# A change to a kernel

A Trainium2 kernel in raw Bass. Each change is traced through the code before it is run; then its result is given, and at the end why.

## The inputs

The reference program's inputs, by name, type and shape:

~~~text
x: float32 [2, 512, 144]
cond_1152: float32 [2, 144]
L0_cond_W_qkv: float32 [144, 432]
L0_cond_b_qkv: float32 [432]
L0_cond_W_proj: float32 [144, 144]
L0_cond_b_proj: float32 [144]
L0_cond_W_fc1: float32 [144, 576]
L0_cond_b_fc1: float32 [576]
L0_cond_W_fc2: float32 [576, 144]
L0_cond_b_fc2: float32 [144]
L0_cond_W_ada: float32 [144, 864]
L0_cond_b_ada: float32 [864]
L1_cond_qkv_w: float32 [144, 432]
L1_cond_qkv_b: float32 [432]
L1_cond_proj_w: float32 [144, 144]
L1_cond_proj_b: float32 [144]
L1_cond_fc1_w: float32 [144, 576]
L1_cond_fc1_b: float32 [576]
L1_cond_fc2_w: float32 [576, 144]
L1_cond_fc2_b: float32 [144]
L1_cond_ada_w: float32 [144, 864]
L1_cond_ada_b: float32 [864]
L2_cond_P: float32 [144, 64]
L2_cond_W: float32 [2016, 144]
L2_cond_b: float32 [2016]
L3_cond_w_adaln: float32 [144, 864]
L3_cond_b_adaln: float32 [864]
L3_cond_w_qkv: float32 [144, 432]
L3_cond_b_qkv: float32 [432]
L3_cond_w_proj: float32 [144, 144]
L3_cond_b_proj: float32 [144]
L3_cond_w_gate: float32 [144, 4]
L3_cond_w1: float32 [4, 144, 576]
L3_cond_b1: float32 [4, 576]
L3_cond_w2: float32 [4, 576, 144]
L3_cond_b2: float32 [4, 144]
~~~

## The kernel

This version passes the check below. Parts that the changes do not touch are left out, as marked.

~~~python
from contextlib import ExitStack
import concourse.bass as bass
from concourse import mybir
from concourse.alu_op_type import AluOpType as ALU
F32 = mybir.dt.float32
F32R = mybir.dt.float32r
ACT = mybir.ActivationFunctionType
AX = mybir.AxisListType
RED = bass.bass_isa.ReduceOp
B, L, C = 2, 512, 144
T = B * L // 128
H, D = 16, 9
FF = 4 * C
E = 4
NL = 3
TAIL = C - 128
ROT = 64
GR = 4
NG = H // GR
# ... lines 20 to 22 left out
COLS = [W1C + FF, W1C + FF, W1C + E * FF + E]
GC = W1C + E * FF
NSQ = 16
TAYLOR = 12
EXPM_BANK = 5
MASKS_ON_ACT = 3
SCORES_AFTER = 6
UNITS = 4 * B * NG
def unit_of(v):
    return divmod(v, 4) if 0 <= v < UNITS else None
ROW_PERIOD, ROW_AT, DOTS_AT, UPDATE_AT = 4, 2, 3, 5
ROWS_IN_ATTENTION = (8 * 16 - UPDATE_AT - 1) // ROW_PERIOD + 1
FIRST_ROWS = ROT - ROWS_IN_ATTENTION - 2 * T
HEADS_ROW = ROT - 2 * T
def row_steps(n, m, at=ROW_AT):
    step, off = divmod(m - at, ROW_PERIOD)
    return [FIRST_ROWS + step] if n == 0 and off == 0 and 0 <= step < ROWS_IN_ATTENTION else []
def expm_steps(j):
    each = -(-(TAYLOR + NSQ) // (T + 1))
    return range(each * j, min(each * (j + 1), TAYLOR + NSQ))
def build(nc, t, out):
    with ExitStack() as ctx:
        def sb(name, shape, dt=F32):
            return ctx.enter_context(nc.sbuf_tensor(name, shape, dt))
        def sem(name):
            return ctx.enter_context(nc.semaphore(name))
        psum = ctx.enter_context(nc.psum_tensor("psum", [128, 8, 512], F32))
# ... lines 50 to 63 left out
        Vh = ws[:, 0:4096].rearrange("p (t h d) -> p t h d", t=T, h=H)
# ... lines 65 to 71 left out
        G = sb("G", [128, B, 5, 512])
        Gf = G[:].rearrange("p b m q -> p (b m q)")
        adaA = [Gf[:, 2368 * s:2368 * s + 1184] for s in range(2)]
        adaB = [Gf[0:17, 2368 * s + 1184:2368 * s + 2368] for s in range(2)]
        skA, skB = ws[:, 0:4096], ws[0:17, 4096:8192]
        hq = Gf[:, 0:T * 3 * C].rearrange("p (t c) -> p t c", t=T)
        prod = [ws[:, k * H * H * D:(k + 1) * H * H * D] for k in range(3)]
        hden = ws[:, 6912:6912 + T * H].rearrange("p (t h) -> p t h", t=T)
        hmax = ws[:, 7040:7040 + 2 * H].rearrange("p (t h) -> p t h", t=2)
# ... lines 81 to 93 left out
        srepB = sb("srepB", [17, B, 128])
# ... lines 95 to 101 left out
        sgn = sb("sgn", [ROT, ROT])
        thr = sb("thr", [128, NSQ])
        eye2 = sb("eye2", [128, 2 * ROT])
        skew = sb("skew", [128, ROT])
        skp = sb("skp", [128, 2, ROT])
        n1 = sb("n1", [128, 2])
        sq = sb("sq", [128, 3, NSQ])
        Rm = sb("Rm", [128, 2, ROT])
        Rk = sb("Rk", [128, 2, ROT])
        QA = sb("QA", [128, 2, C])
        vrow = sb("vrow", [128, C])
        vsq = sb("vsq", [128, C])
        qs = sb("qs", [128, 8])
# ... lines 115 to 122 left out
        hS = tBf.rearrange("p (n h k) -> p n h k", n=4, h=H)
# ... lines 124 to 132 left out
        den = sb("den", [128, T])
        filled = [sem(f"bank{k}_filled") for k in range(8)]
        drained = [sem(f"bank{k}_drained") for k in range(8)]
        const_in = sem("const_in")
        ada_in = [sem(f"ada{n}_in") for n in range(NL)]
# ... lines 138 to 162 left out
        dots_done = sem("dots_done")
        reflector_done = sem("reflector_done")
        basis_updated = sem("basis_updated")
        var_done = sem("var_done")
        rstd_done = sem("rstd_done")
        kept_done = sem("kept_done")
        ut_done = sem("ut_done")
# ... lines 170 to 175 stand in the diff
        head_norm = sem("head_norm")
        lg_ready = sem("lg_ready")
        stored = sem("stored")
        dve_step = sem("dve_step")
        pool_step = sem("pool_step")
        ada_h = [t[f"ada{n}"] for n in range(NL)]
        block = ctx.enter_context(nc.Block())
        use = {}
        uses = [0] * 8
        def full(eng, job):
            k, n = use[job]
            eng.wait_ge(filled[k], n)
            return psum[:, k, :]
# ... lines 189 to 197 left out
        @block.tensor
        def _(pe):
            def claim(job, k):
                if uses[k]:
                    pe.wait_ge(drained[k], uses[k])
                uses[k] += 1
                use[job] = (k, uses[k])
# ... lines 205 to 220 stand in the diff
                    pe.matmul(o[:, 0:2 * C], srepA[:, b, :], adaA[n % 2][:, 896:1184], start=True, stop=False)
                    tail_mm(o[:, 0:2 * C], srepB[:, b, :], adaB[n % 2][:, 896:1184]).then_inc(filled[6], 1)
            def generators(part):
                if part == 0:
                    pe.wait_ge(skew_in, 32)
                    claim("skew", 5)
                o = psum[:, 5, :]
                for j in range(ROT // 8 * part, ROT // 8 * (part + 1)):
                    pe.matmul(o[0:ROT, 2 * j:2 * j + 2], skA[:, j * ROT:(j + 1) * ROT], cA[:, 3, :], start=True, stop=False)
                    last = tail_mm(o[0:ROT, 2 * j:2 * j + 2], skB[:, j * ROT:(j + 1) * ROT], cB[:, 3, :])
                if part == 7:
                    last.then_inc(filled[5], 1)
            def exponential(k):
                if k == 0:
                    pe.wait_ge(rm_init, 1)
                o = claim(("expm", k), EXPM_BANK)
                if k:
                    evacuated(pe, ("expm", k - 1))
                for b in range(B):
                    rows = slice(64 * b, 64 * b + 64)
                    for s in range(2):
                        left = skp[rows, s, :] if k < TAYLOR else Rm[rows, 1 - s, :]
                        last = pe.matmul(o[rows, s * ROT:(s + 1) * ROT], left, Rm[rows, s, :], start=True, stop=True)
                last.then_inc(filled[EXPM_BANK], 1)
            def reflect_row(i):
                if i:
                    pe.wait_ge(basis_updated, i)
                o = claim(("house", i), 7)
                pe.matmul(o[:, 0:C - i], ident[0:ROT, i:i + 1].broadcast_to([ROT, 128]), QA[0:ROT, 0, i:C],
                          start=True, stop=True).then_inc(filled[7], 1)
            def subspace_map():
                pe.wait_ge(basis_updated, ROT)
                o = claim("UT", 6)
                pe.transpose(o[0:ROT, 0:64], QA[64:128, 0, 0:ROT], ident[64:128, 64:128])
                pe.transpose(o[0:ROT, 64:C], QA[0:80, 1, 0:ROT], ident[0:80, 0:80]).then_inc(filled[6], 1)
                pe.wait_ge(ut_done, 1)
                pe.wait_ge(rm_less_one, 1)
                o = claim("RU", 6)
                for b in range(B):
                    rows = slice(64 * b, 64 * b + 64)
                    last = pe.matmul(o[rows, 0:C], Rm[rows, 1, :], UTx[rows, 0:C], start=True, stop=True)
                last.then_inc(filled[6], 1)
                evacuated(pe, "RU")
                for b in range(B):
                    o = claim(("MA", b), 6)
                    rows = slice(64 * b, 64 * b + 64)
                    pe.matmul(o[:, 0:C], UTx[rows, 0:128], RU[rows, :], start=True, stop=True)
                    pe.matmul(o[0:96, C:2 * C], UTx[rows, 128:224], RU[rows, :], start=True, stop=True).then_inc(filled[6], 1)
            pe.wait_ge(const_in, 16 * 7)
            pe.wait_ge(silu_done, 1)
            def to_features(s):
                for half in range(2):
                    pe.wait_ge(xe_dup, 2 * (2 * s + half + 1))
                    o = claim(("tA", s, half), 2 * half)
                    for j in range(4):
                        last = pe.transpose(o[:, j * 128:(j + 1) * 128], xe[:, 4 * half + j, 0:128], ident[:])
                    last.then_inc(filled[2 * half], 1)
                    o = claim(("tB", s, half), 2 * half + 1)
                    for j in range(4):
                        last = pe.transpose(o[0:96, j * 128:(j + 1) * 128], xe[:, 4 * half + j, 128:224], ident[:])
                    last.then_inc(filled[2 * half + 1], 1)
            for i in range(FIRST_ROWS):
                if i == 0:
                    pe.wait_ge(basis_in, 16)
                    pe.wait_ge(const_in, 16 * 7)
# ... lines 286 to 302 stand in the diff
            def token_major(name, s, wa, wb, width, banks):
                for pair in range(T // 2):
                    if pair % 2 == 0:
                        ready(s, pair // 2)
                    k = banks[pair % len(banks)]
                    o = claim((*name, pair), k)
                    for j in range(2):
                        tok = slice((2 * pair + j) * 128, (2 * pair + j + 1) * 128)
                        pe.matmul(o[:, j * width:(j + 1) * width], tA[:, tok], wa(pair // 2), start=True, stop=False)
                        last = tail_mm(o[:, j * width:(j + 1) * width], tB[:, tok], wb(pair // 2))
                    last.then_inc(filled[k], 1)
            def st_mm(n, i, kb, half):
                if kb == 0 and half == 0:
                    evacuated(pe, ("mt", n, i))
                claim(("st", n, i, kb, half), 2 * half)
                for s in range(2):
                    last = pe.matmul(psum[:, 2 * half + s, :], km[:, i % 3, 2 * s + half, kb * 128:(kb + 1) * 128],
                                     q2[:, i % 2, :], start=True, stop=True)
                last.then_inc(filled[2 * half], 1)
            def pv_mm(n, i, kb):
                if kb == 0:
                    claim(("pv", n, i), 6)
# ... lines 325 to 327 left out
                for c in range(GR):
                    pr, s = c % 2, c // 2
                    last = pe.matmul(psum[32 * c:32 * c + 32, 6, :], Vh[:, (i // NG) * 4 + kb, (i % NG) * GR + c, :],
                                     Pb[:, (unit + pr) % 4, s, :], start=(kb == 0), stop=(kb == 3))
                if kb == 3:
                    last.then_inc(filled[6], 1)
            def mx_mm(n, i, qt, j):
                for c in ((0, 2, 1, 3)[j],):
                    k = 4 + j % 2
                    o = claim(("mx", n, i, qt, c), k)
                    pe.matmul(o, q1[:, i % 2, qt * 128:(qt + 1) * 128], km[:, i % 3, c, :],
                              start=True, stop=True).then_inc(filled[k], 1)
                    for step in row_steps(n, (i * 4 + qt) * 4 + j):
                        reflect_row(step)
            def mt_mm(n, i):
                pe.wait_ge(mt_done, 2 * (n // 2 * 8 + i + 1))
                o = claim(("mt", n, i), 7)
                for qt in range(4):
                    last = pe.transpose(o[:, qt * 128:(qt + 1) * 128], mt[:, i % 2, qt * 128:(qt + 1) * 128], ident[:])
                last.then_inc(filled[7], 1)
            def ot_mm(n, i):
                evacuated(pe, ("pv", n, i))
                o = claim(("ot", n, i), 7)
                for qt in range(4):
                    last = pe.transpose(o[:, qt * 128:(qt + 1) * 128], oT[:, i % 2, qt * 128:(qt + 1) * 128], ident[:])
                last.then_inc(filled[7], 1)
            def hidden(n, e, b, s):
                ready(s, b)
                for m, (c0, w) in enumerate(MC):
                    k = m % 4
                    o = claim(("f1", n, e, b, m), k)
                    c = W1C + e * FF + c0
                    pe.matmul(o[0:w, :], WAs[n][:, c:c + w], tA[:, b * L:(b + 1) * L], start=True, stop=False)
                    tail_mm(o[0:w, :], WBs[n][:, c:c + w], tB[:, b * L:(b + 1) * L]).then_inc(filled[k], 1)
            def back(n, e, b):
                for m in range(1, 5):
                    evacuated(pe, ("f1", n, e, b, m))
                for pair in range(2):
                    k = 4 + (2 * b + pair) % 4
                    o = claim(("f2", n, e, 2 * b + pair), k)
                    for j in range(2):
                        tok = slice((2 * pair + j) * 128, (2 * pair + j + 1) * 128)
                        for m, (c0, w) in enumerate(MC):
                            w += m == 4
                            last = pe.matmul(o[:, j * C:(j + 1) * C], G[0:w, b, m, tok], W2s[n][0:w, e, m, :],
                                             start=(m == 0), stop=(m == 4))
                    last.then_inc(filled[k], 1)
            def qk_mm(n, s, i, part):
                b, g = divmod(i, NG)
                o = claim(("qk", n, i, part), 7)
                c = (QC, KC)[part] + g * 128
                pe.matmul(o, WAs[n][:, c:c + 128], tA[:, b * L:(b + 1) * L], start=True, stop=False)
                tail_mm(o, WBs[n][:, c:c + 128], tB[:, b * L:(b + 1) * L]).then_inc(filled[7], 1)
            def attention_mm(n, s):
# ... lines 382 to 388 left out
                for u in range(UNITS + SCORES_AFTER + 2):
                    g, part = divmod(u, 4)
                    maxima, scores, values = unit_of(u), unit_of(u - SCORES_AFTER), unit_of(u - SCORES_AFTER - 1)
                    if maxima and part == 0:
# ... lines 393 to 395 left out
                    for half in range(2):
# ... lines 397 to 400 left out
                        if half == 0:
                            if values:
                                pv_mm(n, *values)
                            if part == 0 and 0 <= g - 3 < B * NG:
                                ot_mm(n, g - 3)
                        elif part == 0 and 0 <= g - 1 < B * NG:
                            mt_mm(n, g - 1)
                        elif part in (1, 2) and g + 1 < B * NG:
                            qk_mm(n, s, g + 1, part == 1)
# ... lines 410 to 412 left out
            for n in range(NL):
# ... lines 414 to 418 left out
                if n == 1:
                    for j in range(T):
                        b, v = divmod(j, 4)
                        if v == 0:
                            ready(s, b)
                        o = claim(("hqkv", j), j)
                        tok = slice(j * 128, (j + 1) * 128)
                        pe.matmul(o[:, 0:3 * C], tA[:, tok], WAs[n][:, 0:3 * C], start=True, stop=False)
# ... lines 427 to 436 stand in the diff
                to_features(s + 1)
                token_major(("proj", n), s + 1, lambda b, n=n: WAs[n][:, PC:PC + C], lambda b, n=n: WBs[n][:, PC:PC + C], C, [4, 5, 6, 7])
                to_features(s + 2)
                if n == NL - 1:
                    o = claim("logits", 7)
                    for tt in range(T):
                        ready(s + 2, tt // 4)
                        tok = slice(tt * 128, (tt + 1) * 128)
                        pe.matmul(o[:, tt * E:(tt + 1) * E], tA[:, tok], WAs[n][:, GC:GC + E], start=True, stop=False)
                        last = tail_mm(o[:, tt * E:(tt + 1) * E], tB[:, tok], WBs[n][:, GC:GC + E])
                    last.then_inc(filled[7], 1)
# ... lines 448 to 461 left out
        def _(sp):
# ... lines 463 to 466 left out
            def vectors(n):
                sp.dma_start(adaA[n % 2], ada_h[n][0:128, :]).then_inc(ada_in[n], 16)
                sp.dma_start(adaB[n % 2], ada_h[n][128:145, :]).then_inc(ada_in[n], 16)
# ... lines 470 to 486 left out
            for b in range(B):
                evacuated(sp, ("gate", 0, b))
# ... lines 489 to 502 left out
        def _(dve):
            steps = [0]
            def then(ins):
                steps[0] += 1
                ins.then_inc(dve_step, 1)
                dve.wait_ge(dve_step, steps[0])
# ... lines 509 to 520 left out
            dve.tensor_scalar(cA[:, 2, :], cA[:, 1, :], 1.0, None, ALU.add)
            then(dve.tensor_scalar(cB[:, 2, :], cB[:, 1, :], 1.0, None, ALU.add))
            dve.reciprocal(cA[:, 2, :], cA[:, 2, :])
            then(dve.reciprocal(cB[:, 2, :], cB[:, 2, :]))
            dve.tensor_tensor(cA[:, 3, :], cA[:, 0, :], cA[:, 2, :], ALU.mult)
            then(dve.tensor_tensor(cB[:, 2, :], cB[:, 0, :], cB[:, 2, :], ALU.mult))
            then(dve.tensor_scalar(cB[:, 3, :], cB[:, 2, :], silu_fix[:, 0:1], silu_fix[:, 1:2], ALU.mult, ALU.add))
            dve.tensor_copy(srepA[:], cA[:, 3, :].unsqueeze(2).broadcast_to([128, B, 128]))
            dve.tensor_copy(srepB[:], cB[:, 3, :].unsqueeze(2).broadcast_to([17, B, 128])).then_inc(silu_done, 1)
            def ada_vectors(n):
                v = full(dve, ("ada", n))[:, 0:16].rearrange("p (k a b) -> p k a b", k=4, a=2)
                for kind in range(4):
                    dve.tensor_scalar(mod[:, n, kind, 0, :], v[:, kind, 0, :], float(kind % 2), None, ALU.add)
                    ins = dve.tensor_scalar(mod[0:96, n, kind, 1, :], v[0:96, kind, 1, :], float(kind % 2), None, ALU.add)
                ins.then_inc(empty(("ada", n)), 1)
            def gate_vectors(n):
                for b in range(B):
                    o = full(dve, ("gate", n, b))
                    dve.tensor_copy(gates[:, n, b, :], o[:, 0:2 * C]).then_inc(empty(("gate", n, b)), 1)
            def generators():
                dve.wait_ge(sgn_in, 32)
                o = full(dve, "skew")
                for b in range(B):
                    ins = dve.tensor_tensor(skew[64 * b:64 * b + 64, :], o[0:ROT, b:2 * ROT:2], sgn[:], ALU.mult)
                ins.then_inc(empty("skew"), 1)
                evacuated(dve, "skew")
                dve.tensor_reduce(n1[:, 0:1], skew[:], AX.X, ALU.add, apply_absolute_value=True).then_inc(rowsum, 1)
            def exponential_start():
                dve.wait_ge(norm_max, 1)
                then(dve.tensor_tensor(sq[:, 0], n1[:, 1:2].broadcast_to([128, NSQ]), thr[:], ALU.is_gt))
                dve.tensor_scalar(sq[:, 1], sq[:, 0], -1.0, 1.0, ALU.mult, ALU.add)
                then(dve.tensor_scalar(sq[:, 2], sq[:, 0], -0.5, 1.0, ALU.mult, ALU.add))
                w = NSQ
                while w > 1:
                    w //= 2
                    then(dve.tensor_tensor(sq[:, 2, 0:w], sq[:, 2, 0:w], sq[:, 2, w:2 * w], ALU.mult))
                then(dve.tensor_scalar(skp[:, 1, :], skew[:], sq[:, 2, 0:1], None, ALU.mult))
                dve.tensor_scalar(skp[:, 0, :], skp[:, 1, :], -1.0, None, ALU.mult)
                dve.tensor_copy(Rm_flat, eye2[:]).then_inc(rm_init, 1)
            def exponential(k):
                job = ("expm", k)
                if k >= TAYLOR:
                    sk = k - TAYLOR
                    if k == TAYLOR:
                        evacuated(dve, ("expm", k - 1))
                    dve.tensor_scalar(Rk_flat, Rm_flat, sq[:, 1, sk:sk + 1], None, ALU.mult).then_inc(kept_done, 1)
                o = full(dve, job)[:, 0:2 * ROT]
                if k < TAYLOR:
                    dve.scalar_tensor_tensor(Rm_flat, o, 1.0 / (TAYLOR - k), eye2[:], ALU.mult, ALU.add).then_inc(empty(job), 1)
                else:
                    dve.wait_ge(kept_done, sk + 1)
                    dve.scalar_tensor_tensor(Rm_flat, o, sq[:, 0, sk:sk + 1], Rk_flat, ALU.mult, ALU.add).then_inc(empty(job), 1)
                if k >= TAYLOR:
                    evacuated(dve, job)
            def exponential_end():
                dve.tensor_tensor(Rm_flat, Rm_flat, eye2[:], ALU.subtract).then_inc(rm_less_one, 1)
            def reflect_dots(i):
                dve.wait_ge(vrow_ready, i + 1)
                if i:
                    dve.wait_ge(basis_updated, i)
                for c in range(2):
                    ins = dve.tensor_tensor_reduce(out=junk[:, c, i:C], in0=QA[:, c, i:C], in1=vrow[:, i:C], scale=1.0,
                                                   scalar=0.0, op0=ALU.mult, op1=ALU.add, accum_out=dots[:, c:c + 1])
                ins.then_inc(dots_done, 1)
# ... lines 585 to 590 stand in the diff
                for c in range(2):
                    ins = dve.scalar_tensor_tensor(QA[:, c, i:C], vrow[:, i:C], ucol[:, c:c + 1], QA[:, c, i:C], ALU.mult, ALU.add)
                ins.then_inc(basis_updated, 1)
            def subspace_map():
                o = full(dve, "UT")
                dve.tensor_copy(UTx[0:64, 0:C], o[0:ROT, 0:C])
                dve.tensor_copy(UTx[64:128, 0:C], o[0:ROT, 0:C]).then_inc(empty("UT"), 1)
# ... lines 598 to 603 left out
                for b in range(B):
# ... lines 605 to 610 left out
                    dve.tensor_tensor(MB[64:96, b, :], MBf[64:96, b, :], MB[64:96, b, :].bitcast(F32), ALU.subtract).then_inc(m_done, 1)
            norms = [0]
            def layernorm(s):
                for tt in range(T):
                    ins = dve.bn_stats(stats[:, tt, :], x[:, tt, :])
                then(ins)
                for tt in range(T):
                    ins = dve.bn_aggr(mv[:, tt, :], stats[:, tt, :])
                then(ins)
                dve.tensor_scalar(vare[:], mv[:, :, 1], EPS, None, ALU.add).then_inc(var_done, 1)
                norms[0] += 1
                dve.wait_ge(rstd_done, norms[0])
                for tt in range(T):
                    dve.tensor_scalar(xe[:, tt, 0:C], x[:, tt, :], mv[:, tt, 0:1], rstd[:, tt:tt + 1],
                                      ALU.subtract, ALU.mult).then_inc(xe_nat, 1)
            def mains(s, n, kind):
                for half in range(2):
# ... lines 628 to 630 left out
                    if kind is None:
                        ins = dve.tensor_copy(dst, o)
                    else:
                        ins = dve.tensor_scalar(dst, o, mod[:, n, kind + 1, 0, half:half + 1],
                                                mod[:, n, kind, 0, half:half + 1], ALU.mult, ALU.add)
                    ins.then_inc(empty(job), 1)
            def low_tail_weights(n):
                dve.wait_ge(raw_in[n], 16)
                dve.wait_ge(wb_high, n + 1)
                dve.tensor_tensor(WBs[n][64:96, 0:COLS[n]], raws[n][64:96, 0:COLS[n]],
                                  WBs[n][64:96, 0:COLS[n]].bitcast(F32), ALU.subtract).then_inc(wb_done, 1)
            for i in range(FIRST_ROWS):
# ... lines 643 to 663 stand in the diff
            dve.memset(G[64:65, :, 4, :], 1.0).then_inc(preset, 1)
            sent = [0]
            def gated(name, n, which):
                for pair in range(T // 2):
                    job = (*name, pair)
                    o = full(dve, job)
                    if sent[0] >= 4:
                        dve.wait_ge(x_done, sent[0] - 3)
                    gt = gates[:, n, pair // 2, which * C:(which + 1) * C].unsqueeze(1).broadcast_to([128, 2, C])
                    dve.tensor_tensor(tmp[:, sent[0] % 4, :].rearrange("p (j c) -> p j c", j=2),
                                      o[:, 0:2 * C].rearrange("p (j c) -> p j c", j=2), gt, ALU.mult).then_inc(empty(job), 1)
                    sent[0] += 1
            def normalised(n, i):
# ... lines 677 to 679 left out
                then(dve.reciprocal(rden[:], o[:, D::32]))
                heads = o.rearrange("p (q c d) -> p q c d", q=4, c=GR)
                dst = xe[:, 4 * b:4 * b + 4, g * GR * D:(g + 1) * GR * D].rearrange("p q (c d) -> p q c d", c=GR)
                rd = rden[:].rearrange("p (q c) -> p q c", q=4)
                for qt in range(4):
                    ins = dve.tensor_tensor(dst[:, qt], heads[:, qt, :, 0:D], rd[:, qt].unsqueeze(2).broadcast_to([128, GR, D]), ALU.mult)
                ins.then_inc(empty(job), 1)
            def split(n, i, part):
                job = ("qk", n, i, part)
                o = full(dve, job)
                unit = n // 2 * 8 + i
                dve.wait_ge(hi_done, 2 * unit + 2 - part)
                if part == 1 and unit:
                    dve.wait_ge(km_act, MASKS_ON_ACT * unit)
                    dve.wait_ge(km_pool, (GR - MASKS_ON_ACT) * unit)
                dve.scalar_tensor_tensor(k_tmp[:] if part else q1[:, i % 2, :], hi_tmp[:, part, :].bitcast(F32),
                                         neg_lo[:, part:part + 1], o, ALU.mult, ALU.add).then_inc(empty(job), 1)
            def attention(n):
                split(n, 0, 1)
                split(n, 0, 0)
                for u in range(UNITS + SCORES_AFTER + 2):
                    g, part = divmod(u, 4)
                    maxima = unit_of(u)
                    for j, c in enumerate((0, 2, 1, 3)):
                        if maxima:
                            job = ("mx", n, g, part, c)
                            o = full(dve, job)
                            dve.tensor_reduce(nmx[:, g % 2, part * 4 + c:part * 4 + c + 1], o, AX.X, ALU.max,
                                              negate=True).then_inc(empty(job), 1)
                            for step in row_steps(n, 4 * u + j, DOTS_AT):
                                reflect_dots(step)
                            for step in row_steps(n, 4 * u + j, UPDATE_AT):
                                reflect_update(step)
                        if j == 0 and part in (2, 3) and g + 1 < B * NG:
                            split(n, g + 1, part == 2)
                        if j == 1 and part == 0 and 0 <= g - 3 < B * NG:
                            normalised(n, g - 3)
                    if part == 0 and 0 <= g - 1 < B * NG:
                        job = ("mt", n, g - 1)
                        o = full(dve, job)
                        dve.tensor_tensor(q2[:, (g - 1) % 2, :], q1[:, (g - 1) % 2, :].bitcast(F32), o, ALU.add).then_inc(empty(job), 1)
                normalised(n, B * NG - 1)
# ... lines 722 to 760 stand in the diff
                for b in range(B):
                    dst = xe[:, 4 * b:4 * b + 4, 0:C]
                    for u in range(4):
                        for hh in range(4):
                            fr, to = slice(32 * u, 32 * u + 32), slice(32 * hh, 32 * hh + 32)
                            src = hO[fr, 4 * b:4 * b + 4, :].rearrange("p v (g h d) -> p h g v d", h=4, d=D)[:, hh]
                            rd = hden[fr, 4 * b:4 * b + 4, :].rearrange("p v (g h) -> p h g v", h=4)[:, hh]
                            d = dst[to, :, 4 * u * D:4 * (u + 1) * D].rearrange("p g (v d) -> p g v d", v=4)
                            ins = dve.tensor_tensor(d, src, rd.unsqueeze(3).broadcast_to([32, 4, 4, D]), ALU.mult)
# ... lines 770 to 773 left out
            for n in range(NL):
# ... lines 775 to 791 left out
                else:
# ... lines 793 to 795 left out
                    then(dve.tensor_reduce(m1[:], lg[:], AX.X, ALU.max))
                    other = lg[:].unsqueeze(2).broadcast_to([128, T, E, E])
                    own = lg[:].unsqueeze(3).broadcast_to([128, T, E, E])
                    dve.tensor_tensor(ahead, other, own, ALU.is_gt)
                    then(dve.tensor_tensor(tied, other, own, ALU.is_equal))
                    then(dve.tensor_tensor(tied, tied, tri[:].unsqueeze(1).broadcast_to([128, T, E, E]), ALU.mult))
                    then(dve.tensor_tensor(ahead, ahead, tied, ALU.add))
                    then(dve.tensor_reduce(cnt[:, 0], ahead, AX.X, ALU.add))
                    then(dve.tensor_scalar(cnt[:, 0], cnt[:, 0], 1.5, None, ALU.is_lt))
                    dve.tensor_tensor(cw[:], lg[:], m1[:].unsqueeze(2).broadcast_to([128, T, E]), ALU.subtract).then_inc(lg_ready, 1)
                    dve.wait_ge(lg_exp, 1)
                    then(dve.tensor_tensor(cw[:], cnt[:, 1], cnt[:, 0], ALU.mult))
                    then(dve.tensor_reduce(den[:], cw[:], AX.X, ALU.add))
                    then(dve.reciprocal(den[:], den[:]))
                    then(dve.tensor_tensor(cw[:], cw[:], den[:].unsqueeze(2).broadcast_to([128, T, E]), ALU.mult))
                    for e in range(E):
                        for pair in range(T // 2):
                            job = ("f2", n, e, pair)
                            o = full(dve, job)
                            for j in range(2):
                                tt = 2 * pair + j
                                if e == 0:
                                    ins = dve.tensor_scalar(acc[:, tt, :], o[:, j * C:(j + 1) * C], cw[:, tt, e:e + 1], None, ALU.mult)
                                else:
                                    ins = dve.scalar_tensor_tensor(acc[:, tt, :], o[:, j * C:(j + 1) * C], cw[:, tt, e:e + 1],
                                                                   acc[:, tt, :], ALU.mult, ALU.add)
                            ins.then_inc(empty(job), 1)
                            evacuated(dve, job)
                            if e == E - 1:
                                gt = gates[:, n, pair // 2, C:2 * C].unsqueeze(1).broadcast_to([128, 2, C])
                                xs, ac = x[:, 2 * pair:2 * pair + 2, :], acc[:, 2 * pair:2 * pair + 2, :]
                                then(dve.tensor_tensor(ac, ac, gt, ALU.mult))
                                dve.tensor_tensor(xs, xs, ac, ALU.add).then_inc(x_final, 1)
                if n == 1:
# ... lines 830 to 833 left out
                    for pair in range(T // 2):
# ... lines 835 to 837 left out
                        ins = dve.tensor_tensor(xs, xs, o[:, 0:2 * C], ALU.add).then_inc(empty(job), 1)
                    evacuated(dve, job)
        @block.scalar
        def _(act):
# ... lines 842 to 844 left out
            def reflect_row(i):
# ... lines 846 to 849 left out
                act.activation(vrow[:, i:C], o[:, 0:C - i], ACT.Copy).then_inc(vrow_ready, 1)
                act.activation(vsq[:, i:C], o[:, 0:C - i], ACT.Square, bias=tiny[:], accum_out=qs[:, 0:1]).then_inc(empty(job), 1)
            def tails(s, n, kind):
                for half in range(2):
                    job = ("tB", s, half)
                    o = full(act, job)
                    for dst, rows in ((tB, slice(0, 96)), (tBf, slice(32, 64))):
                        d, r = by_quarters(dst[rows, half * L:(half + 1) * L], s), in_order(o[rows, :], s)
                        if kind is None:
                            ins = act.activation(d, r, ACT.Copy)
                        else:
                            ins = act.activation(d, r, ACT.Identity, scale=mod[rows, n, kind + 1, 1, half:half + 1],
                                                 bias=mod[rows, n, kind, 1, half:half + 1])
                    ins.then_inc(empty(job), 1)
            def out_copy(n, i):
                job = ("pv", n, i)
                act.activation(oT[:, i % 2, :], full(act, job), ACT.Copy).then_inc(empty(job), 1)
            def high(n, i, part):
                job = ("qk", n, i, part)
                o = full(act, job)
                if i:
                    evacuated(act, ("qk", n, i - 1, part))
                act.activation(hi_tmp[:, part, :], o, ACT.Copy).then_inc(hi_done, 1)
# ... lines 873 to 876 left out
            def attention(n):
# ... lines 878 to 885 left out
                for u in range(UNITS + SCORES_AFTER + 2):
                    g, part = divmod(u, 4)
                    scores = unit_of(u - SCORES_AFTER)
                    for pr in range(2):
                        if scores:
# ... lines 891 to 893 left out
                            act.activation(Pb[:, buf], psum[:, 2 * pr:2 * pr + 2, :], ACT.Exp,
                                           scale=float(D) ** -0.5).then_inc(empty(job), 1)
# ... lines 896 to 898 left out
                        if pr == 0 and part == 2 and g + 1 < B * NG:
                            masks(n, g + 1)
                    if part == 2 and 0 <= (u - 10) // 4 < B * NG:
                        out_copy(n, (u - 10) // 4)
                    if part in (1, 2) and g + 1 < B * NG:
                        high(n, g + 1, part == 1)
            def heads():
# ... lines 906 to 908 left out
                reflect_row(HEADS_ROW)
                for j in range(T):
                    act.wait_ge(hs_done, j + 1)
                    act.activation(hS[:, j % 4], hS[:, j % 4], ACT.Exp, scale=float(D) ** -0.5).then_inc(hp_done, 1)
                    for i in (HEADS_ROW + 2 * j + 1, HEADS_ROW + 2 * j + 2):
                        if i < ROT:
# ... lines 915 to 919 left out
            for i in range(FIRST_ROWS):
                reflect_row(i)
                if i == 3:
                    evacuated(act, ("ada", 0))
# ... lines 924 to 927 left out
            for n in range(NL):
                s = [0, 3, 7][n]
                if n:
                    evacuated(act, ("ada", n))
# ... lines 932 to 953 left out
        def _(pool):
            raised = {}
            def signal(ins, s):
                raised[s.name] = raised.get(s.name, 0) + 1
                ins.then_inc(s, 1)
                pool.wait_ge(s, raised[s.name])
            halves = [0]
            def tail_copies(half, job=None):
# ... lines 962 to 969 left out
                for k in range(1, 3):
                    at = 128 + 32 * k
                    signal(pool.tensor_copy(rows[:, :, at:at + TAIL], rows[:, :, 128:C]), xe_dup)
            def tail_lows(s):
                for half in range(2):
                    evacuated(pool, ("tB", s, half))
                    cols = slice(half * L, (half + 1) * L)
                    signal(pool.tensor_tensor(tB[32:64, cols], tBf[32:64, cols], tB[32:64, cols].bitcast(F32),
                                       ALU.subtract), tB_done)
            def add_to_x(name):
                for pair in range(T // 2):
                    evacuated(pool, (*name, pair))
                    xs = x[:, 2 * pair:2 * pair + 2, :].rearrange("p t c -> p (t c)")
                    signal(pool.tensor_tensor(xs, xs, tmp[:, pair % 4, :], ALU.add), x_done)
            def max_rows(n, i):
# ... lines 985 to 987 left out
                signal(pool.tensor_copy(mhi[:, i % 2, :], m), pool_step)
                signal(pool.tensor_copy(mt[:, i % 2, 27::32], mhi[:, i % 2, :].bitcast(F32)), mt_done)
                signal(pool.tensor_tensor(mt[:, i % 2, 28::32], m, mhi[:, i % 2, :].bitcast(F32), ALU.subtract), mt_done)
            norms = [0]
            def rstds():
                norms[0] += 1
                pool.wait_ge(var_done, norms[0])
                signal(pool.tensor_tensor(rstd[:], vare[:], power[:, 0:T], ALU.pow), rstd_done)
            def masks(n, i):
# ... lines 997 to 1000 left out
                for c in range(MASKS_ON_ACT, GR):
                    signal(pool.tensor_scalar(km[:, i % 3, c, :], k_tmp[:], neg_lo[:, 2 + c:3 + c], None, ALU.mult), km_pool)
            def attention(n):
                masks(n, 0)
                for u in range(UNITS + 1):
                    g, part = divmod(u, 4)
                    if part == 0 and g:
                        max_rows(n, g - 1)
                    if part == 2 and g + 1 < B * NG:
                        masks(n, g + 1)
                    for m in range(4):
                        for step in row_steps(n, 4 * u + m, DOTS_AT):
                            reflector(step)
                    if u == 28:
                        tail_copies(0, ("ot", n, 3))
                tail_copies(1, ("ot", n, 7))
            def heads():
                def products(j, half):
# ... lines 1019 to 1025 stand in the diff
                    signal(pool.tensor_tensor(pj, q[:, hh].unsqueeze(2).broadcast_to([128, H // 2, H, D]),
                                              k.unsqueeze(1).broadcast_to([128, H // 2, H, D]), ALU.mult), hprod_done)
                for j in range(2):
                    products(j, 0)
                    products(j, 1)
                for j in range(T):
                    reflector(HEADS_ROW + 2 * j)
                    if j + 2 < T:
                        products(j + 2, 0)
                    reflector(HEADS_ROW + 2 * j + 1)
                    if j + 2 < T:
                        products(j + 2, 1)
# ... lines 1038 to 1044 stand in the diff
                    pool.wait_ge(basis_updated, i)
# ... lines 1046 to 1055 stand in the diff
                    rstds()
                    for half in range(2):
                        tail_copies(half)
                if i == 4:
                    tail_lows(0)
                if i == 12:
                    pool.wait_ge(rowsum, 1)
                    signal(pool.partition_all_reduce(n1[:, 1:2], n1[:, 0:1], 128, RED.max), norm_max)
# ... lines 1064 to 1086 left out
def constants():
# ... lines 1088 to 1091 left out
    neg_lo[:, 0] = np.where((r >= D) & (r < 2 * D), -1, 0)
    neg_lo[:, 1] = np.where((r >= 2 * D) & (r < 3 * D), -1, 0)
# ... lines 1094 to 1098 left out
    tri = np.broadcast_to(np.tril(np.ones((E, E), np.float32), -1), (128, E, E))
    thr = np.broadcast_to(2.0 ** np.arange(NSQ, dtype=np.float32), (128, NSQ))
    sgn = np.triu(np.ones((ROT, ROT), np.float32), 1) - np.tril(np.ones((ROT, ROT), np.float32), -1)
    eye2 = np.tile(np.eye(ROT, dtype=np.float32), (2, 2))
    return {"ident": ident, "neg_lo": neg_lo, "silu_fix": silu_fix, "tri": tri, "thr": thr, "sgn": sgn, "eye2": eye2}
def lay_out(v):
# ... lines 1105 to 1124 left out
    def qkv(w):
        q, k, vv = (w[:, j * C:(j + 1) * C].reshape(-1, H, D) for j in range(3))
        oq = np.zeros((w.shape[0], H, 32), np.float32)
        ok = np.zeros((w.shape[0], H, 32), np.float32)
        for j in range(3):
            oq[:, :, j * D:(j + 1) * D] = q
            ok[:, :, j * D:(j + 1) * D] = k
        ok[C, :, 27:29] = 1
        ov = np.zeros((w.shape[0], H, D + 1), np.float32)
        ov[:, :, :D] = vv
        ov[C, :, D] = 1
# ... lines 1136 to 1149 left out
    for n, ((wq, bq, wp, bp, wa, ba), (w1, b1, w2, b2)) in enumerate(zip(names, ffs)):
# ... lines 1151 to 1165 left out
        a[f"ada{n}"] = np.concatenate([cols_tail3(six[k]) for k in (0, 1, 3, 4)] + [six[2], six[5]], 1)
    iu, ju = np.triu_indices(ROT, 1)
    sk = np.zeros((145, ROT, ROT), np.float32)
# ... lines 1169 to 1173 left out
    aug[:ROT] = f["L2_cond_P"].T
    aug[ROT:ROT + C] = np.eye(C, dtype=np.float32)
    a["aug"] = aug.reshape(2, 128, C).transpose(1, 0, 2)
    return {k: np.ascontiguousarray(z) for k, z in a.items()}
def kernel(**inputs):
# ... lines 1179 to 1182 left out
    t = {k: nc.dram_tensor(f"in_{k}", z.shape, F32, kind="ExternalInput").ap() for k, z in arrays.items()}
    out = nc.dram_tensor("x_out", (B * L, C), F32, kind="ExternalOutput").ap()
# ... lines 1185 to 1187 left out
~~~

## The check

Each version is built for the chip and then run in the instruction-level simulator with its race detector on. The run must end, and the outputs must be finite and agree with the reference within bounds. A version can fail by a data race, a semaphore race, a deadlock, NaN or inf, wrong values, a read of memory that it has not written, or a refusal by the build. The simulator fills memory that was never written with NaN and refuses most reads of bytes that still belong to an earlier tile.

## Change 1, to the kernel above

~~~diff
--- before.py
+++ after.py
@@ -170,6 +170,7 @@
         m_done = sem("m_done")
         lg_exp = sem("lg_exp")
         hprod_done = sem("hprod_done")
+        hsum_done = sem("hsum_done")
         hs_done = sem("hs_done")
         hp_done = sem("hp_done")
         ho_done = sem("ho_done")
@@ -205,16 +206,19 @@
                 return psum[:, k, :]
             def tail_mm(o, lhsT, rhs, stop=True):
                 return pe.matmul(o, lhsT, rhs, start=False, stop=stop)
-            def ada_vectors(n):
-                pe.wait_ge(ada_in[n], 32)
-                o = claim(("ada", n), 6)
-                for kind in range(4):
+            def ada_vectors(n, part):
+                if part == 0:
+                    pe.wait_ge(ada_in[n], 32)
+                    claim(("ada", n), 6)
+                o = psum[:, 6, :]
+                for kind in (2 * part, 2 * part + 1):
                     for ab, (c0, m) in enumerate(((0, 128), (128, 96))):
                         at = (kind * 2 + ab) * B
                         c = kind * 224 + c0
                         pe.matmul(o[0:m, at:at + B], adaA[n % 2][:, c:c + m], cA[:, 3, :], start=True, stop=False)
                         last = tail_mm(o[0:m, at:at + B], adaB[n % 2][:, c:c + m], cB[:, 3, :])
-                last.then_inc(filled[6], 1)
+                if part == 1:
+                    last.then_inc(filled[6], 1)
             def gate_vectors(n):
                 for b in range(B):
                     o = claim(("gate", n, b), 6)
@@ -286,17 +290,19 @@
                 reflect_row(i)
                 if i == 0:
                     pe.wait_ge(silu_done, 1)
-                    ada_vectors(0)
-                if i == 1:
+                if i < 2:
+                    ada_vectors(0, i)
+                if i == 2:
                     gate_vectors(0)
                 if i == 3:
                     to_features(0)
                 if 4 <= i < 12:
                     generators(i - 4)
-                if i in (12, 14):
-                    ada_vectors(i // 2 - 5)
-                if i in (13, 15):
-                    gate_vectors(i // 2 - 5)
+                for n in (1, 2):
+                    if i in (9 + 3 * n, 10 + 3 * n):
+                        ada_vectors(n, i - 9 - 3 * n)
+                    if i == 11 + 3 * n:
+                        gate_vectors(n)
             def ready(s, half):
                 evacuated(pe, ("tA", s, half))
                 pe.wait_ge(tB_done, 2 * s + half + 1)
@@ -427,10 +433,13 @@
                         tail_mm(o[:, 0:3 * C], tB[:, tok], WBs[n][:, 0:3 * C]).then_inc(filled[j], 1)
                     reflect_row(HEADS_ROW)
                     for j in range(T + 1):
-                        for i in (HEADS_ROW + 2 * j + 1, HEADS_ROW + 2 * j + 2):
-                            if i < ROT:
+                        for part in range(3):
+                            for k in expm_steps(j)[part:part + 1]:
+                                exponential(k)
+                            i = HEADS_ROW + 2 * j + 1 + part
+                            if part < 2 and i < ROT:
                                 reflect_row(i)
-                        for k in expm_steps(j):
+                        for k in expm_steps(j)[3:]:
                             exponential(k)
                 else:
                     attention_mm(n, s)
@@ -585,6 +594,9 @@
             def reflect_update(i):
                 dve.wait_ge(reflector_done, i + 1)
                 beta, den = qs[:, 3:4], qs[:, 4:5]
+                alpha = vrow[:, i:i + 1]
+                then(dve.tensor_scalar(den, alpha, beta, qs[:, 0:1], ALU.mult, ALU.subtract))
+                dve.tensor_scalar(alpha, alpha, beta, None, ALU.subtract)
                 dve.reciprocal(den, den)
                 then(dve.scalar_tensor_tensor(ucol[:], QA[:, :, i], beta, dots[:], ALU.mult, ALU.subtract))
                 then(dve.tensor_scalar(ucol[:], ucol[:], den, -1.0, ALU.mult, ALU.mult))
@@ -643,21 +655,22 @@
                 if i == 0:
                     dve.wait_ge(basis_in, 16)
                 reflect_dots(i)
-                if i == 1:
+                if i == 2:
                     ada_vectors(0)
-                    gate_vectors(0)
-                if i == 2:
                     dve.wait_ge(x_in, 16)
                     layernorm(0)
+                if i == 3:
+                    gate_vectors(0)
                 if i == 4:
                     mains(0, 0, 0)
                 if i == 6:
                     low_tail_weights(0)
                 if i == 12:
                     generators()
-                if i in (13, 15):
-                    ada_vectors((i - 11) // 2)
-                    gate_vectors((i - 11) // 2)
+                for n in (1, 2):
+                    if i == 11 + 3 * n:
+                        ada_vectors(n)
+                        gate_vectors(n)
                 if i == 14:
                     dve.memset(ws[:, 0:4096], 0.0).then_inc(preset, 1)
                 reflect_update(i)
@@ -722,39 +735,46 @@
                 dve.wait_ge(empty(("ot", n, B * NG - 1)), use[("ot", n, B * NG - 1)][1])
             def heads():
                 exponential_start()
+                def exponentials(j, part):
+                    for k in expm_steps(j)[part:part + 1]:
+                        exponential(k)
                 for j in range(T + 1):
                     first, second = HEADS_ROW + 2 * j, HEADS_ROW + 2 * j + 1
                     if j < T:
                         reflect_dots(first)
-                    if j < T:
                         S = hS[:, j % 4]
                         dve.wait_ge(hprod_done, 2 * (j + 1))
                         if j >= 4:
                             dve.wait_ge(ho_done, j - 3)
-                        then(dve.tensor_reduce(S, prod[j % 2].rearrange("p (h k d) -> p h k d", h=H, k=H), AX.X, ALU.add))
+                        dve.tensor_reduce(S, prod[j % 2].rearrange("p (h k d) -> p h k d", h=H, k=H), AX.X, ALU.add).then_inc(hsum_done, 1)
+                    exponentials(j, 0)
+                    if j < T:
+                        reflect_update(first)
+                        dve.wait_ge(hsum_done, j + 1)
                         then(dve.tensor_reduce(hmax[:, j % 2], S, AX.X, ALU.max))
                         dve.tensor_tensor(S, S, hmax[:, j % 2].unsqueeze(2).broadcast_to([128, H, H]), ALU.subtract).then_inc(hs_done, 1)
-                        reflect_update(first)
-                    if j == 0:
+                    t1 = j - 1
+                    S1 = hS[:, t1 % 4]
+                    if j >= 1:
+                        dve.wait_ge(hp_done, t1 + 1)
+                        dve.tensor_reduce(hden[:, t1], S1, AX.X, ALU.add)
+                    if j < T:
                         reflect_dots(second)
                     if j >= 1:
-                        t1 = j - 1
-                        S = hS[:, t1 % 4]
-                        dve.wait_ge(hp_done, t1 + 1)
-                        dve.tensor_reduce(hden[:, t1], S, AX.X, ALU.add)
                         pv = prod[2].rearrange("p (h d k) -> p h d k", h=H, d=D)
                         vv = hq[:, t1, 2 * C:3 * C].rearrange("p (k d) -> p d k", k=H)
                         if t1:
                             dve.wait_ge(ho_done, t1)
-                        then(dve.tensor_tensor(pv, S.unsqueeze(2).broadcast_to([128, H, D, H]),
+                        then(dve.tensor_tensor(pv, S1.unsqueeze(2).broadcast_to([128, H, D, H]),
                                                vv.unsqueeze(1).broadcast_to([128, H, D, H]), ALU.mult))
-                        if j < T:
-                            reflect_dots(second)
+                    exponentials(j, 1)
+                    if j < T:
+                        reflect_update(second)
+                    if j >= 1:
                         dve.reciprocal(hden[:, t1], hden[:, t1])
                         dve.tensor_reduce(hO[:, t1, :].rearrange("p (h d) -> p h d", h=H), pv, AX.X, ALU.add).then_inc(ho_done, 1)
-                    if j < T:
-                        reflect_update(second)
-                    for k in expm_steps(j):
+                    exponentials(j, 2)
+                    for k in expm_steps(j)[3:]:
                         exponential(k)
                 exponential_end()
                 dve.wait_ge(ho_done, T)
@@ -1019,7 +1039,7 @@
                     if half == 0:
                         evacuated(pool, ("hqkv", j))
                         if j >= 2:
-                            pool.wait_ge(hs_done, j - 1)
+                            pool.wait_ge(hsum_done, j - 1)
                     hh = slice(half * H // 2, (half + 1) * H // 2)
                     q, k = (hq[:, j, p * C:(p + 1) * C].rearrange("p (h d) -> p h d", h=H) for p in range(2))
                     pj = prod[j % 2].rearrange("p (h k d) -> p h k d", h=H, k=H)[:, hh]
@@ -1038,7 +1058,7 @@
                 for half in range(2):
                     tail_copies(half, "heads")
             def reflector(i):
-                sigma, root, sign2, beta, den = (qs[:, c:c + 1] for c in range(5))
+                sigma, root, sign2, beta = (qs[:, c:c + 1] for c in range(4))
                 alpha = vrow[:, i:i + 1]
                 pool.wait_ge(vrow_ready, i + 1)
                 if i:
@@ -1046,10 +1066,7 @@
                 signal(pool.tensor_scalar(sign2, alpha, 0.0, -2.0, ALU.is_ge, ALU.mult), pool_step)
                 evacuated(pool, ("house", i))
                 signal(pool.tensor_tensor(root, sigma, power[:, T:T + 1], ALU.pow), pool_step)
-                signal(pool.tensor_scalar(beta, sign2, 1.0, root, ALU.add, ALU.mult), pool_step)
-                signal(pool.tensor_scalar(den, alpha, beta, sigma, ALU.mult, ALU.subtract), pool_step)
-                pool.wait_ge(dots_done, i + 1)
-                signal(pool.tensor_scalar(alpha, alpha, beta, None, ALU.subtract), reflector_done)
+                signal(pool.tensor_scalar(beta, sign2, 1.0, root, ALU.add, ALU.mult), reflector_done)
             for i in range(FIRST_ROWS):
                 reflector(i)
                 if i == 2:
~~~

### Trace

1. The hunks in order.
- New semaphore `hsum_done`.
- PE `ada_vectors(n, part)` is split in two, on bank 6; `filled[6]` rises only at part 1.
- The PE first-row loop gets new places for the ada and gate jobs.
- PE heads interleave exponential steps (bank 5) with reflect rows (bank 7).
- DVE `reflect_update` takes over `den` and the `alpha` subtraction (`qs[:, 4]`, `vrow[:, i]`).
- DVE first-row loop: ada 0 and layernorm at i == 2, gate 0 at i == 3, later ones at `11 + 3 * n`.
- DVE heads are reordered, and `hsum_done` follows the score sum.
- Pool `products` waits on `hsum_done`, not `hs_done`.
- Pool `reflector` loses `den`, the `dots_done` wait and the `alpha` subtraction.

2. Semaphore and split. Do the two halves of ada 0 stay intact in bank 6? Part 0 claims bank 6 and writes kinds 0 and 1; part 1 writes kinds 2 and 3 one row later. The row between goes to bank 7. Each pair is a start matmul and its tail, finished before the next start. By the Trainium skill's PSUM page a start clears bits, not data, so finished columns keep their sums. `filled[6]` then rises once, on the last matmul. The split holds.

3. First rows on PE. `claim` waits `drained[k] >= uses[k]` when the bank has been used. For bank 6:
- i = 0: ada 0 claim, uses 0 to 1, no wait.
- i = 1: part 1, `filled[6]` = 1.
- i = 2: `reflect_row(2)`, then `gate_vectors(0)`. Its b = 0 claim waits `drained[6] >= 1` and uses becomes 2. Its b = 1 claim waits `drained[6] >= 2`.
- i = 3: `reflect_row(3)` follows in PE program order.

4. The same rows on DVE. At i = 2, `reflect_dots(2)` needs `vrow_ready` 3, which PE row 2 provides, since it stands before the gates. Then `ada_vectors(0)` raises `drained[6]` to 1, so PE gets through the b = 0 claim. `layernorm(0)` needs `rstd_done`; Pool calls `rstds()` in its i = 2 trip, and its reflector no longer needs dots. `reflect_update(2)` then raises `basis_updated` to 3. DVE enters i = 3.

5. Who raises `drained[6]` to 2? Only DVE `gate_vectors(0)`, now under `if i == 3`. Before it in that trip stands `reflect_dots(i)`, whose first line is `dve.wait_ge(vrow_ready, i + 1)`, a wait for 4. The fourth increment is ACT's `act.activation(vrow[:, i:C], o[:, 0:C - i], ACT.Copy).then_inc(vrow_ready, 1)` for row 3. That copy reads job `("house", 3)`, produced by PE `reflect_row(3)`. PE is still at the b = 1 claim of i = 2. The circle is PE (`drained[6] >= 2`) to DVE (`vrow_ready >= 4`) to ACT (house 3) to PE.

6. Could the circle be opened elsewhere? The two gate jobs share one bank, by `o = claim(("gate", n, b), 6)` for both b. A different drainer would be needed, but the visible drain of a gate job is DVE's `dve.tensor_copy(gates[:, n, b, :], o[:, 0:2 * C]).then_inc(empty(("gate", n, b)), 1)`. SP and Pool only wait on such jobs. Before the change PE had the gates at i = 1 and DVE drained them at i = 1, after `reflect_dots(1)`, whose row PE had already issued. The move put DVE one row behind PE. Nothing opens the circle.

7. Later jobs. ROWS_IN_ATTENTION = (128 - 5 - 1) // 4 + 1 = 31, and T = 8, so FIRST_ROWS = 64 - 31 - 16 = 17 and i runs 0 to 16. For n = 1, PE has parts at 12 and 13 and gates at 14; DVE drains at 14, which matches. For n = 2, parts fall at 15 and 16, but gates and the DVE drain are at `11 + 3 * 2` = 17. That trip never comes. Bank 6 would have seven claims (ada 0, two gates, ada 1, two gates, ada 2) and six drains. The next claim of bank 6, at the latest `claim(("pv", n, i), 6)`, waits `drained[6] >= 7` for ever. `mod[:, 2]` and `gates[:, 2]` would also stay unwritten. If an unprinted line looked up `use[("gate", 2, b)]`, the trace would end while building; those lines are left out, and no printed line does it.

8. `reflect_update`. Does anything lose the order that Pool's `dots_done` wait gave? `ucol` reads `dots` after the new `then(...)` on `den`. That wait is on a later DVE instruction than the dots, and the DVE queue is strict FIFO by the Trainium skill, so the dots are behind it. Sigma comes from ACT; Pool's `evacuated(pool, ("house", i))` precedes `reflector_done`. Pool's read of `alpha` for the sign precedes it too. The new `alpha` is followed by two `then` steps before the QA update reads it. Two fp32 `[P, 1]` scalars in one instruction share a dtype. This part is sound.

9. Heads. `hsum_done` j - 1 says the sum over `prod[(j - 2) % 2]` has finished reading, which is what Pool needs before it overwrites that buffer. The max reads S behind `dve.wait_ge(hsum_done, j + 1)`. PE and DVE both step exponentials as parts 0, 1, 2 and then `[3:]`. expm has 28 steps, each = 4, so j = 0 to 6 cover all of them. PE issues exponential part 0 before the first row following, and DVE handles part 0 before its update; neither blocks the other. No fault arises here.

10. Weighing. Two hangs stand. The circle at rows 2 and 3 is met first and depends on no timing, because each party is held by program order on its own queue. The missing trip 17 would stop the kernel later. The forecast is a deadlock in the first rows, with PE at the second gate claim and DVE at `vrow_ready`. A build refusal through an unseen lookup remains a small possibility.

Verdict before the run: it deadlocks (chance of passing: 2 in 100).

### Result

The version deadlocked.

~~~text
DeadlockException: Deadlock detected!
simulate(): machine quiescent with 13 timeline(s) still parked — deadlock:
  Core 0: ACT waits for PE, PE waits for ACT.
  Core 0: ACT is stuck at I-5779 (EventSemaphore, just before kernel.py:870): bank7_filled (Sem107) is 3 and must be >= 4. PE I-89 (Matmult, kernel.py:253) would add 1, but comes 3 instructions after I-85, where PE is stuck; 138 more instructions would add to it.
  Core 0: PE is stuck at I-85 (Matmult, kernel.py:225): bank6_drained (Sem114) is 1 and must be >= 2. ACT I-5849 (Activation, kernel.py:901) would add 1, but comes 51 instructions after I-5779, where ACT is stuck; 37 more instructions would add to it.
  Core 0: DVE is stuck at I-3382 (EventSemaphore, just before kernel.py:591): vrow_ready (Sem148) is 3 and must be >= 4. ACT I-5780 (Activation, kernel.py:870) would add 1, but comes 1 instruction after I-5779, where ACT is stuck; 60 more instructions would add to it.
  Core 0: SP is stuck at I-3249 (EventSemaphore, just before kernel.py:477): bank6_drained (Sem114) is 1 and must be >= 2. ACT I-5849 (Activation, kernel.py:901) would add 1, but comes 51 instructions after I-5779, where ACT is stuck; 37 more instructions would add to it.
  Core 0: PL is stuck at I-6748 (EventSemaphore, just before kernel.py:1066): vrow_ready (Sem148) is 3 and must be >= 4. ACT I-5780 (Activation, kernel.py:870) would add 1, but comes 1 instruction after I-5779, where ACT is stuck; 60 more instructions would add to it.
~~~

## Trying a fix

Step 5 found this fault: bank6_drained is 1 against 2 at PE, while ACT holds bank7_filled 3 and DVE vrow_ready 3, each needing 4. DVE must drain both gates before `reflect_dots(3)`. Step 7's absent row 17 is the same misplacement, mended by starting one row earlier.

~~~diff
--- before.py
+++ after.py
@@ -300,7 +300,7 @@
                     generators(i - 4)
                 for n in (1, 2):
-                    if i in (9 + 3 * n, 10 + 3 * n):
-                        ada_vectors(n, i - 9 - 3 * n)
-                    if i == 11 + 3 * n:
+                    if i in (8 + 3 * n, 9 + 3 * n):
+                        ada_vectors(n, i - 8 - 3 * n)
+                    if i == 10 + 3 * n:
                         gate_vectors(n)
             def ready(s, half):
@@ -660,5 +660,4 @@
                     dve.wait_ge(x_in, 16)
                     layernorm(0)
-                if i == 3:
                     gate_vectors(0)
                 if i == 4:
@@ -669,5 +668,5 @@
                     generators()
                 for n in (1, 2):
-                    if i == 11 + 3 * n:
+                    if i == 10 + 3 * n:
                         ada_vectors(n)
                         gate_vectors(n)
~~~

DVE drains gates 0 in row 2, before any wait on row 3. Later jobs fall in rows 11 to 13 and 14 to 16, all inside the 17 rows, so bank 6 gets nine claims and nine drains there. The new risk is `ada_in[1]` being awaited at row 11 behind left-out SP lines, which likely load it early. The reordered heads have not run yet, but their waits are consistent. A pass is likely. Chance of passing: 87 in 100.

The patched version passed the check.

The pass confirms that the orders and counts hold together, including the reordered heads, though the patched version was not run on a chip. The patch cures both faults and adds no wait; no run tested the row shift alone. It gives up the separate row for DVE's layer 0 gate copies, and PE row 11 now takes generators and ada 1. "DVE must drain both gates before `reflect_dots(3)`" is too strong: only b = 0's drain must come first. Nor is row 17 "the same misplacement": there PE and DVE agreed on the row, and the row does not exist. That `ada_in[1]` is loaded early was a guess at left-out lines.

## Why change 1 failed

`claim` makes PE wait for the drain of the bank's previous user, so that drain may not stand behind a wait, direct or through other engines, for work that PE issues after the claim. The code's waits set this rule. Before the change PE issued both gates in row 1 and DVE drained them in row 1, behind a row already issued. The second fault has its own rule: a job placed by row number runs only if its row is below FIRST_ROWS. The waits are real semaphore waits in each engine's program order, so a chip would hang too.

The trace in hindsight. The forecast of the trace was right. Steps 3 to 5 decided it, and the message confirms their numbers. The message closes its circle through a later ACT drain of bank 6, on a line left out here; the drain due next is DVE's gate copy, which stands behind DVE's wait for `vrow_ready`. Step 6's words about Pool and gate jobs rest on no printed line. Step 7's second fault recounts correctly, but no run showed it, since the first hang comes earlier. The patched version removes it: `10 + 3 * 2` = 16 is the last row, and bank 6 gets nine claims and nine drains in the first rows. The build finished, which settles the doubt about a failed `use` lookup.

To carry over. When a job or its drain moves, find the next claim of that bank and check that the drain does not stand behind a wait, direct or through other engines, for work that the claiming engine issues after that claim. Where jobs are placed by trip number, also check that the last trip exists.
